# A change to a kernel

A Trainium2 kernel in raw Bass. Each change is traced through the code before it is run; then its result is given, and at the end why.

## The inputs

From the reference program:

~~~python
kernel_name = 'mk_decoder_preln_d1_seqx_r4_2c1977'
~~~

The reference program's inputs, by name, type and shape:

~~~text
x: float32 [4, 1024, 256]
ctx_1024: float32 [4, 64, 256]
mask_Bx1x1xS2_ik0: int32 [4, 1, 1, 64]
mask_1x1xSxS2_ik0: int32 [1, 1, 1024, 64]
L0_attn_q_proj_w: float32 [256, 256]
L0_attn_k_proj_w: float32 [256, 256]
L0_attn_v_proj_w: float32 [256, 256]
L0_attn_b_proj_w: float32 [4, 256]
L0_attn_q_conv_w: float32 [256, 4]
L0_attn_k_conv_w: float32 [256, 4]
L0_attn_v_conv_w: float32 [256, 4]
L0_attn_fir_short_w: float32 [4, 64, 3]
L0_attn_fir_long_w: float32 [4, 64, 31]
L0_attn_fg_w1: float32 [256, 448]
L0_attn_fg_b1: float32 [256]
L0_attn_fg_w2: float32 [4, 256]
L0_attn_fg_b2: float32 [4]
L0_attn_logit_temp: float32 [1]
L0_attn_o_norm_w: float32 [64]
L0_attn_o_proj_w: float32 [256, 256]
L0_xattn_Wq: float32 [256, 256]
L0_xattn_bq: float32 [256]
L0_xattn_Wk: float32 [256, 256]
L0_xattn_bk: float32 [256]
L0_xattn_Wv: float32 [256, 256]
L0_xattn_bv: float32 [256]
L0_ffn_gate_w: float32 [8, 256]
L0_ffn_lb_bias: float32 [8]
L0_ffn_expert_gate_w: float32 [8, 128, 256]
L0_ffn_expert_up_w: float32 [8, 128, 256]
L0_ffn_expert_down_w: float32 [8, 256, 128]
L0_ffn_shared_gate_w: float32 [256, 256]
L0_ffn_shared_up_w: float32 [256, 256]
L0_ffn_shared_down_w: float32 [256, 256]
~~~

## The kernel

This version passes the check below. Parts that the changes do not touch are left out, as marked.

~~~python
from contextlib import ExitStack
import numpy as np
import concourse.bass as bass
from concourse import mybir
ALU = mybir.AluOpType
ACT = mybir.ActivationFunctionType
AX = mybir.AxisListType
F32 = mybir.dt.float32
BF16 = mybir.dt.bfloat16
I32 = mybir.dt.int32
P = 128
B, L, D = 4, 1024, 256
G = 2
GT = L // G
T = GT // P
H, DH = 4, 64
HT = T * H
CK = D // P
CONV, FS, FL = 4, 3, 31
HALO = FL - 1
TAPS = 20
N_TAPS = CK * (FL - TAPS)
XH, XD, S2 = 16, 16, 64
NPAIR = XH // 2
E, EI = 8, 128
# ... lines 26 to 41 stand in the diff
                           ("fg2", CK * 4), ("o", CK * D), ("route", CK * E), ("xq", CK * D), ("xk", CK * D),
# ... lines 43 to 48 stand in the diff
        for i, n in enumerate(names):
            plan.append((n, banks[i % len(banks)]))
    for g in range(G):
        names = ["hsT0", "hsT1"] + [f"proj{j}" for j in range(6)] + ["stat"]
# ... lines 53 to 63 stand in the diff
        names += ["dmT", "logit"] + [f"sl{t}" for t in range(T)]
        names += ["oT0", "oT1", "oproj0", "oproj1"]
        ring([f"{n}.{g}" for n in names], MAIN_BANKS)
# ... lines 67 to 70 left out
        ring([f"{n}.{g}" for n in names], CROSS_BANKS)
# ... lines 72 to 74 left out
        ring([f"{n}.{g}" for n in ("x2T0", "x2T1", "route")], CROSS_BANKS)
    bank = dict(plan)
    seen = [0] * 8
    index = {}
    for n, k in plan:
        index[n] = seen[k]
        seen[k] += 1
    return bank, index, seen
# ... lines 83 to 90 stand in the diff
}
def decoder(nc, x, ctxT, pad_row, pad_col, sub, subT, const_d, param_d, weight_d, ffn_d, out, x2_d, xnT_d):
    bank_of, fill_index, fills_per_batch = psum_plan()
    es = ExitStack()
    with es:
        def sb(name, shape, dt=F32):
            return es.enter_context(nc.sbuf_tensor(name, shape, dt))
# ... lines 98 to 103 left out
        filled = [sem(f"bank{i}_filled") for i in range(8)]
        drained = [sem(f"bank{i}_drained") for i in range(8)]
        const = sb("const", [P, NCONST])
        param = sb("param", [P, NPARAM])
        wt = sb("wt", [P, NWEIGHT])
        def cst(n, rows=slice(0, P)):
            return const[rows, CONST[n][0]:CONST[n][1]]
# ... lines 111 to 119 left out
        minus_half = sb("minus_half", [P, 16])
# ... lines 121 to 134 left out
        rn = sb("rn", [P, T, 8])
        beta = sb("beta", [P, T, H])
        rb = sb("rb", [P, T, H])
        sc = sb("sc", [P, T, H])
        kvt = sb("kvt", [P, T, 512])
        Y = sb("Y", [P, HT, P])
        A = sb("A", [P, HT, P])
        attnT = sb("attnT", [P, HT, P])
# ... lines 143 to 160 stand in the diff
        h1T = A[:, 8:16, :].rearrange("p (c a) b -> p c (a b)", c=CK)
        gw = sb("gw", [P, 8, T, 4])
        gs = sb("gs", [P, 4, T])
        om = attnT[:, 0:8, :].rearrange("p (t a) b -> p t (a b)", t=T)
        oss = sb("oss", [P, HT])
        orn = sb("orn", [P, HT])
        osq = Y[:, 0:8, :].rearrange("p (t a) b -> p t (a b)", t=T)
# ... lines 168 to 189 left out
        rden = sb("rden", [P, T, NPAIR, 2])
        xo = sb("xo", [P, D])
        route = sb("route", [P, B * G * T, E])
# ... lines 193 to 199 stand in the diff
                self.eng, self.b = eng, b
            def wait(self, name, k):
                self.eng.wait_ge(sem(name), plus(self.b, SIGNALS[name], k + PRIMED.get(name, 0)))
            def filled(self, name):
                k = bank_of[name]
                self.eng.wait_ge(filled[k], plus(self.b, fills_per_batch[k], fill_index[name] + 1))
                return banks[k]
            def drained(self, name):
                k = bank_of[name]
                self.eng.wait_ge(drained[k], plus(self.b, fills_per_batch[k], fill_index[name] + 1 + 1))
            def bank_free(self, name):
                k = bank_of[name]
                self.eng.wait_ge(drained[k], plus(self.b, fills_per_batch[k], fill_index[name] + 1))
                return banks[k]
        def full(ins, name):
            ins.then_inc(filled[bank_of[name]], 1)
        def free(ins, name):
            ins.then_inc(drained[bank_of[name]], 1)
        def done(ins, name, n=1):
            counted[name] = counted.get(name, 0) + n
            ins.then_inc(sem(name), n)
        tables_loaded = sem("tables_loaded")
        w_loaded = sem("weights_loaded")
# ... lines 223 to 229 stand in the diff
            def at(self, b, g):
                self.b, self.g, self.k = b, g, 0
            def step(self, ins):
                self.k += 1
                ins.then_inc(self.sem, 1)
                return self.k
            def after(self, k):
                self.eng.wait_ge(self.sem, plus(self.b, sum(self.per), sum(self.per[:self.g]) + k))
            def link(self, ins):
                self.after(self.step(ins))
            def end(self):
                assert self.k == self.per[self.g], (self.sem, self.g, self.k)
# ... lines 242 to 246 left out
        def pipeline(eng, prep, main, cross):
            for piece in prep(0, 0).values():
                piece()
            main(0, 0, idle, prep(0, 1))
            for b in range(B - 1):
                main(b, 1, cross(b, 0), prep(b + 1, 0))
                main(b + 1, 0, cross(b, 1), prep(b + 1, 1))
# ... lines 254 to 260 stand in the diff
            return ffw[k][:, i * 768:(i + 1) * 768]
        def expert(e):
            base = expert_flat(e)
            return (base[:, 0:256].rearrange("p (c n) -> p c n", c=2),
                    base[:, 256:512].rearrange("p (c n) -> p c n", c=2), base[:, 512:768])
        fx = [Y[:, 0:8, :].rearrange("p (c a) b -> p c (a b)", c=CK),
              Y[:, 8:16, :].rearrange("p (c a) b -> p c (a b)", c=CK)]
# ... lines 268 to 274 stand in the diff
            sp.dma_start(param[:, :], param_d).then_inc(tables_loaded, 16)
            sp.dma_start(wt[:, :], weight_d).then_inc(w_loaded, 16)
            sp.dma_start(subi, sub.rearrange("(t p) k -> p t k", p=P)).then_inc(w_loaded, 16)
# ... lines 278 to 302 left out
            for g in range(G):
                load_rows(0, g)
            load_context(0)
            for b in range(B - 1):
                store_rows(b, 0, True)
                Signals(sp, b).wait("kblk_ready", 1)
                passed()
                load_context(b + 1)
# ... lines 311 to 317 stand in the diff
            store_rows(B - 1, 1, False)
            for name in ("x2_stored", "xnT_stored"):
# ... lines 320 to 323 left out
            def store_result(b, g):
                sp.wait_ge(sem("ff_y_used"), b * (G * 9) + g * 9 + 9 + 1)
# ... lines 326 to 338 left out
            sp.wait_ge(sem("y_stored"), B * G * 16)
        @block.tensor
        def _(pe):
            mm, tr = pe.matmul, pe.transpose
            ident = cst("ident")
            pe.wait_ge(tables_loaded, 16 * 2)
            pe.wait_ge(w_loaded, 16 * 3)
            pe.wait_ge(setup_dve, N_DVE_SETUP)
            pe.wait_ge(setup_pool, N_POOL_SETUP)
# ... lines 348 to 353 left out
            def cross(b, g):
# ... lines 355 to 378 left out
                def queries():
# ... lines 380 to 388 left out
                def masked_scores(t):
                    def piece():
# ... lines 391 to 394 left out
                        for c in range(CK):
                            n = f"sx{t}{c}.{g}"
                            o = s.bank_free(n)
                            ov = o[:, :].rearrange("p (h k) -> p h k", h=8)
# ... lines 399 to 439 left out
                def routing():
# ... lines 441 to 446 left out
                    at = WEIGHT["route"][0]
# ... lines 448 to 462 left out
            def prep(b, g):
# ... lines 464 to 480 left out
                def beta_logits():
                    n = f"stat.{g}"
                    o = s.bank_free(n)
                    at = WEIGHT["beta"][0]
# ... lines 485 to 488 left out
                def stat():
                    n = f"stat.{g}"
                    o = banks[bank_of[n]]
                    at = CONST["headsel"][0]
# ... lines 493 to 505 left out
            def main(b, g, x, p):
                s = Signals(pe, b)
                for t in range(T):
                    n = f"kv{t}.{g}"
                    o = s.bank_free(n)
                    tt = slice(t * P, (t + 1) * P)
# ... lines 512 to 514 left out
                    for c in range(CK):
                        last = tr(o[:, (2 + c) * P:(3 + c) * P],
                                  vT[:, c, HALO + t * P:HALO + (t + 1) * P], ident)
                    full(last, n)
                s.wait("keys_ready", 2 * g + 2)
                for t in range(T):
                    for r in range(2):
                        n = f"gram{t}{r}.{g}"
                        o = s.bank_free(n)
                        for i in range(2):
# ... lines 525 to 641 stand in the diff
                        r, i = h % 2, h // 2
                        w_ = UW[:, t * H + h, 64:128]
                        mm(o[DH * r:DH * r + DH, i * P:(i + 1) * P], w_, attnT[:, t * H + h, :],
                           start=True, stop=True)
                        last = mm(o[DH * r:DH * r + DH, 256 + i * DH:256 + (i + 1) * DH], w_,
                                  kvt[:, t, h * DH:(h + 1) * DH], start=True, stop=True)
                    full(last, n)
                x["values", 1, 3]()
                n = f"gm.{g}"
                o = s.bank_free(n)
                s.wait("fir_done", 2 * g + 2)
                s.wait("tap_added", N_TAPS * (g + 1))
                for i in range(4):
                    src = (sht, lng)[i // 2]
# ... lines 656 to 658 left out
                def gate_hidden(m, i):
                    n = f"h1{'ab'[m]}.{g}"
                    o = s.bank_free(n) if i == 0 else banks[bank_of[n]]
                    if m == 0 and i == 2:
                        s.drained(f"gm.{g}")
# ... lines 664 to 668 left out
                for t in range(T):
                    s.drained(f"wa{t}.{g}")
                    if t > 0:
                        s.drained(f"state{t - 1}.{g}")
                    first = t == 0 and g == 0
                    n = f"state{t}.{g}"
                    o = s.bank_free(n)
                    for i in range(2):
                        cc = slice(i * P, (i + 1) * P)
# ... lines 678 to 702 left out
                s.wait("delta_ready", 4 * g + 4)
# ... lines 704 to 712 left out
                at = WEIGHT["fg2"][0]
# ... lines 714 to 755 left out
            for b in range(B):
                for g in range(G):
                    pe.wait_ge(sem(f"fx{g}_loaded"), b * 32 + 32)
                    def hidden(e):
                        k = b * (G * ES) + g * ES + e
                        wg_, wu_, _ = expert(e)
                        pe.wait_ge(sem("ff_h_ready"), k if (g or e > 1) else b * (G * ES) + 1)
# ... lines 763 to 769 left out
                    def down(e, srcs, slot):
                        pe.wait_ge(sem("ff_h_ready"), b * (G * ES) + g * ES + e + 2)
                        k = b * (G * 9) + g * 9 + slot
                        pe.wait_ge(sem("ff_y_used"), k if (g or slot > 1) else b * (G * 9) + 1)
# ... lines 774 to 788 left out
        def _(act):
            act.wait_ge(tables_loaded, 16 * 2)
            act.wait_ge(w_loaded, 16 * 3)
            act.wait_ge(setup_dve, N_DVE_SETUP)
            act.wait_ge(setup_pool, N_POOL_SETUP)
            act.activation(rtemp[:, 1:2], rtemp[:, 0:1], ACT.Exp, scale=-1.0).then_inc(sem("temp_exp"), 1)
            act.wait_ge(sem("temp_exp"), 1)
            act.activation(rtemp[:, 2:3], rtemp[:, 1:2], ACT.Ln, bias=cst("ones")[:, 0:1]).then_inc(sem("temp_ln"), 1)
            def evac(out_, in_, name, func=ACT.Copy, **kw):
                free(act.activation(out_, in_, func, **kw), name)
            def cross(b, g):
                s = Signals(act, b)
                def rows():
# ... lines 802 to 808 left out
                    for c in range(CK):
                        n = f"x1T{c}.{g}"
                        o = s.filled(n)
                        s.wait("xnT_stored", 16 * g)
                        evac(xnT[:, c, :], o[:, :], n)
                def probs(u, j):
# ... lines 815 to 830 left out
            def prep(b, g):
# ... lines 832 to 845 left out
                def silu(j):
                    def piece():
                        s.wait("conv_ready", 6 * g + j + 1)
                        dst = kq[:, j % 2, j // 2, :] if j < 4 else vT[:, j % 2, HALO:]
                        done(act.activation(dst, cv[:, j % 2, :], ACT.Silu), "act_ready")
                        if j == 2:
                            s.wait("act_ready", 6 * g + 2)
                            for r in range(2):
                                done(act.activation(kz[:, r, :, :], kq[:, :, 0, :], ACT.Copy,
                                                    scale=cst("headsel")[:, r:r + 1]), "keys_ready")
# ... lines 856 to 869 left out
            def main(b, g, x, p):
                s = Signals(act, b)
                for t in range(T):
# ... lines 873 to 878 stand in the diff
                        j, c = TAPS + i // CK, i % CK
                        if i >= 4:
                            s.wait("tap_added", N_TAPS * g + i - 3)
# ... lines 882 to 930 stand in the diff
                o = s.filled(n)
                evac(gmT[:, :], o[:, :], n)
                for t in range(T):
# ... lines 934 to 937 left out
                    for r in range(2):
                        rr = slice(DH * r, DH * r + DH)
# ... lines 940 to 951 left out
                s.wait("gate_ready", 2 * g + 1)
# ... lines 953 to 957 left out
                s.wait("mix_ready", g + 1)
# ... lines 959 to 971 left out
            act.wait_ge(drained[bank_of["route.1"]], B * fills_per_batch[bank_of["route.1"]] + 1)
            act.activation(coef[:, :, :], route[:, :, :], ACT.Sigmoid).then_inc(sem("route_scores"), 1)
            for b in range(B):
                for g in range(G):
                    for e in range(ES):
                        k = b * (G * ES) + g * ES + e
                        act.wait_ge(sem("ff_gate"), k + 1)
                        act.wait_ge(sem("ff_h_ready"), k if (g or e > 1) else b * (G * ES) + 1)
                        act.activation(fg[e % 2], banks[e % 2][:, :], ACT.Silu).then_inc(sem("ff_silu"), 1)
        @block.gpsimd
        def _(pool):
            n_setup = [0]
            def once(ins):
                n_setup[0] += 1
                ins.then_inc(setup_pool, 1)
                pool.wait_ge(setup_pool, n_setup[0])
            once(pool.memset(minus_half[:, :], -0.5))
# ... lines 989 to 995 stand in the diff
            once(pool.memset(UW[:, :, :], 0.0))
            once(pool.memset(Va[0:64, :, 32:33], 1.0))
            once(pool.memset(Va[64:128, :, 33:34], 1.0))
            once(pool.memset(aug[:, :], 0.0))
            once(pool.memset(MT[:, :, :, :], 0.0))
            once(pool.memset(S[:, :, :, :], 0.0))
            assert n_setup[0] == N_POOL_SETUP
# ... lines 1003 to 1005 left out
                pool.sem_inc(sem(n), 1)
            for n in PRIMED:
# ... lines 1008 to 1013 stand in the diff
                done(pool.tensor_tensor(rstd[i][:, :], rstd[i][:, :], minus_half[:, 0:T], ALU.pow),
                     f"{tag}_rstd_ready")
            def cross(b, g):
                s = Signals(pool, b)
                own_x.at(b, g)
# ... lines 1019 to 1024 left out
            def prep(b, g):
# ... lines 1026 to 1034 left out
                def rnorm():
                    s.drained(f"stat.{g}")
                    own_p.link(pool.tensor_tensor(rn[:, :, :], st[:, :, 0:8],
                                                  eps[:, 1, 0:8].unsqueeze(1).broadcast_to([P, T, 8]), ALU.add))
                    done(pool.tensor_tensor(rn[:, :, 4:8], rn[:, :, 4:8],
                                            minus_half[:, 0:4].unsqueeze(1).broadcast_to([P, T, 4]), ALU.pow),
                         "rnorm_ready")
                    own_p.end()
                return {"norm1": norm1, "squares": squares, "rnorm": rnorm}
# ... lines 1044 to 1065 stand in the diff
                    hh = slice(t * H, (t + 1) * H)
                    ins = pool.tensor_tensor(Y[:, hh, 0:64], kvt[:, t, 256:512].rearrange("p (h c) -> p h c", h=H),
                                          rb[:, t, :].unsqueeze(2).broadcast_to([P, H, DH]), ALU.mult)
                    done(ins, "rows_ready")
# ... lines 1070 to 1075 stand in the diff
                    if i >= CK:
                        s.wait("tap_added", N_TAPS * g + i - 1)
# ... lines 1078 to 1089 stand in the diff
                done(pool.tensor_tensor(orn[:, :], oss[:, :], minus_half[:, 0:HT], ALU.pow), "orms_ready")
                p["squares"]()
                p["rnorm"]()
            pipeline(pool, prep, main, cross)
        @block.vector
        def _(dve):
# ... lines 1096 to 1098 left out
            def once(ins):
                n_setup[0] += 1
                ins.then_inc(setup_dve, 1)
                dve.wait_ge(setup_dve, n_setup[0])
            once(V.tensor_copy(ident_b[:, :], cst("ident")))
            once(V.tensor_copy(ones_b[:, :], cst("ones")))
# ... lines 1105 to 1122 left out
            head, own, own_x = Steps(dve, "dve_head_step", (2,)), Steps(dve, "dve_step", DVE_MAIN), \
# ... lines 1124 to 1145 left out
            def cross(b, g):
                s = Signals(dve, b)
                step, after, link = own_x.step, own_x.after, own_x.link
# ... lines 1149 to 1249 left out
            def prep(b, g):
# ... lines 1251 to 1254 left out
                def first():
# ... lines 1256 to 1265 left out
                def conv(j):
                    def piece():
# ... lines 1268 to 1272 left out
                        for i in range(1, CONV):
                            ins = V.scalar_tensor_tensor(cv[:, j % 2, :], pre[:, j, i:i + GT], cw(i),
# ... lines 1275 to 1285 left out
            def main(b, g, x, p):
                s = Signals(dve, b)
                step, after, link = own.step, own.after, own.link
# ... lines 1289 to 1291 left out
                def fir(g, lo, hi):
                    for j in range(lo, hi):
                        for c in range(CK):
                            w_ = param[:, PARAM["fir_l"][0] + c * FL + j:PARAM["fir_l"][0] + c * FL + j + 1]
                            src = vT[:, c, j:j + GT]
                            if j == 0:
                                k = step(V.tensor_scalar(lng[:, c, :], src, w_, None, ALU.mult))
                            else:
                                after(fir_k[c])
                                ins = V.scalar_tensor_tensor(lng[:, c, :], src, w_, lng[:, c, :], ALU.mult, ALU.add)
                                if j == TAPS - 1:
                                    done(ins, "fir_begun")
                                    continue
                                k = step(ins)
                            fir_k[c] = k
                def fir_short(g):
                    for j in range(FS):
                        for c in range(CK):
                            w_ = param[:, PARAM["fir_s"][0] + c * FS + j:PARAM["fir_s"][0] + c * FS + j + 1]
                            src = vT[:, c, FL - FS + j:FL - FS + j + GT]
                            if j == 0:
                                fir_k["s", c] = step(V.tensor_scalar(sht[:, c, :], src, w_, None, ALU.mult))
                            else:
                                after(fir_k["s", c])
                                ins = V.scalar_tensor_tensor(sht[:, c, :], src, w_, sht[:, c, :], ALU.mult, ALU.add)
# ... lines 1317 to 1324 left out
                s.wait("rnorm_ready", 2 * g + 1)
                link(V.tensor_tensor(rb[:, :, :], beta[:, :, :], rn[:, :, 4:8], ALU.mult))
                done(V.tensor_tensor(sc[:, :, :], rb[:, :, :], rn[:, :, 4:8], ALU.mult), "scales_ready")
                s.wait("scales_ready", g + 1)
                for t in range(T):
                    for r in range(2):
                        n = f"gram{t}{r}.{g}"
                        o = s.filled(n)
# ... lines 1333 to 1404 stand in the diff
                    o = s.filled(n)
                    V.tensor_tensor(QeT[:, :, t * P:(t + 1) * P], kq[:, :, 1, t * P:(t + 1) * P],
                                    o[:, 0:256].rearrange("p (i c) -> p i c", i=2), ALU.subtract)
                    for r in range(2):
                        rr = slice(DH * r, DH * r + DH)
                        last = V.tensor_tensor(MT[rr, t, :, rr],
                                               cst("eye64", rr).unsqueeze(1).broadcast_to([DH, 2, DH]),
                                               o[rr, 256:384].rearrange("p (i c) -> p i c", i=2), ALU.subtract)
                    free(last, n)
                x["values", 1]()
                s.wait("rnorm_ready", 2 * g + 2)
# ... lines 1416 to 1438 left out
                s.wait("exp_ready", g + 1)
# ... lines 1440 to 1451 left out
                s.wait("gate_ready", 2 * g + 2)
                for t0 in range(0, T, 2):
                    tt = (t0, t0 + 1)
# ... lines 1455 to 1498 left out
            dve.wait_ge(drained[bank_of["route.1"]], B * fills_per_batch[bank_of["route.1"]] + 1)
# ... lines 1500 to 1570 left out
        wrong = {n: (SIGNALS.get(n), c) for n, c in counted.items() if B * SIGNALS.get(n, 0) != c}
        assert not wrong, wrong
def constants():
    c = np.zeros((P, NCONST), np.float32)
    p, q = np.arange(P)[:, None], np.arange(P)[None, :]
    def put(name, v):
        a, z = CONST[name]
        c[:, a:z] = v
# ... lines 1579 to 1593 stand in the diff
def kernel(**inputs):
    import concourse.bacc as _bacc
    from concourse import mybir as _mybir
    from concourse.bass_utils import run_bass_kernel_spmd as _run
    a = {n: np.asarray(v) for n, v in inputs.items()}
    f = np.float32
# ... lines 1600 to 1606 left out
    def spread(v):
        return np.broadcast_to(v.reshape(1, -1), (P, v.size))
# ... lines 1609 to 1638 left out
    for n, v in feeds.items():
        v = np.ascontiguousarray(v)
        arrays[n + "_in"] = v
        aps.append(nc.dram_tensor(n + "_in", v.shape, _mybir.dt.from_np(v.dtype), kind="ExternalInput").ap())
# ... lines 1643 to 1648 left out
~~~

## The check

Each version is built for the chip and then run in the instruction-level simulator with its race detector on. The run must end, and the outputs must be finite and agree with the reference within bounds. A version can fail by a data race, a semaphore race, a deadlock, NaN or inf, wrong values, a read of memory that it has not written, or a refusal by the build. The simulator fills memory that was never written with NaN and refuses most reads of bytes that still belong to an earlier tile. The race detector takes semaphore waits and drains, with what follows from them, as order. Queue order serves between TensorE's matmuls and transposes, except in the row-tile case below; on another engine it does not order a compute instruction's write after an earlier compute instruction's read, whatever the distance. It also counts as data races, when nothing orders them, two engines on one PSUM bank and 32-partition quadrant, reads included; two matmuls from different row tiles of one tiling mode into one bank and quadrant; and two Pool instructions in which different Q7 cores both read or both write the same 16 partitions, the cores being counted from each operand's start partition. A wait on an engine's compute instruction covers its earlier compute instructions. Most reads of SBUF or PSUM bytes last written under another tensor's name are refused, padding included.

## Change 1, to the kernel above

~~~diff
--- before.py
+++ after.py
@@ -26,16 +26,17 @@
 ES = 10
 NEG = -1.0e9
 MIN_LOCAL = 0.05
-LEVELS = (1, 2, 4, 8, 16, 32, 64)
+QB = 32
+NQ = P // QB
+HALF = QB // 2
 def columns(spec):
     at, out = 0, {}
     for name, width in spec:
         out[name] = (at, at + width)
         at += width
     return out, at
-CONST, NCONST = columns([("ident", P), ("lower", P), ("upper", P)] + [(f"level{s}", P) for s in LEVELS]
-                        + [("eye64", DH), ("headsel", 2), ("mean_s", P), ("mean_l", P), ("ones", P),
-                           ("head16", 8), ("eye32", 32), ("before", E * E), ("past", 32)])
+CONST, NCONST = columns([("ident", P), ("lower", P), ("upper", P), ("rows32", HALF * QB)] + [("eye64", DH), ("headsel", 2), ("mean_s", P), ("mean_l", P), ("ones", P),
+                           ("head16", 8), ("before", E * E), ("past", 32)])
 PARAM, NPARAM = columns([("conv", 6 * CONV), ("fir_s", CK * FS), ("fir_l", CK * FL), ("fg_b1", CK),
                          ("bq", CK), ("bk", CK), ("bv", D), ("fg_b2", 4), ("lb", E), ("temp", 1), ("onorm", 1)])
 WEIGHT, NWEIGHT = columns([("k", CK * D), ("q", CK * D), ("v", CK * D), ("beta", CK * H), ("fg1", 4 * D),
@@ -43,6 +44,7 @@
                            ("xv", CK * D)])
 DVE_MAIN, DVE_CROSS, DVE_PREP = (63, 63), (24, 20), (24, 24)
 MAIN_BANKS, PREP_BANKS, CROSS_BANKS = (0, 1, 2), (3, 7), (4, 5, 6)
+SOLVE_BANKS = (1, 2, 3, 7)
 def psum_plan():
     plan = []
     def ring(names, banks):
@@ -53,11 +55,11 @@
         ring([f"{n}.{g}" for n in names], PREP_BANKS)
         ring([f"kv{t}.{g}" for t in range(T)], MAIN_BANKS)
         ring([f"gram{t}{i}.{g}" for t in range(T) for i in range(2)], MAIN_BANKS)
-        names = ["P1"]
-        for s in LEVELS[1:5]:
-            names += [f"P{s}", f"D{s}"]
-        names += ["P32a", "P32b", "R32a", "R32b", "T32a", "T32b", "P64a", "P64b", "R64a", "R64b"]
-        names += [f"uw{t}" for t in range(T)] + [f"wa{t}" for t in range(T)] + ["gm"]
+        ring([f"N{t}.{g}" for t in range(T)], MAIN_BANKS)
+        for t in range(T):
+            for q in range(NQ):
+                plan.append((f"solve{t}{q}.{g}", SOLVE_BANKS[t]))
+        names = [f"wa{t}" for t in range(T)] + ["gm"]
         for t in range(T):
             names += [f"state{t}", f"out{t}"]
         ring([f"{n}.{g}" for n in ("h1a", "h1b")], PREP_BANKS)
@@ -83,8 +85,8 @@
 SIGNALS = {
     "x0_loaded": 16, "x1_loaded": 16, "hs_stats_ready": 2, "hs_rstd_ready": 2, "hs_rows_ready": 2,
     "conv_ready": 12, "act_ready": 12, "keys_ready": 4, "squares_ready": 8, "rnorm_ready": 4,
-    "fir_begun": 4, "tap_ready": 2 * N_TAPS, "tap_added": 2 * N_TAPS, "fir_done": 4, "level1_ready": 8, "level_ready": 12, "rows_ready": 16, "scales_ready": 2, "compact_ready": 10,
-    "blocks_ready": 10, "inverse_ready": 2, "blocks_cleared": 4, "delta_ready": 8, "exp_ready": 2, "gate_ready": 4, "mix_ready": 2,
+    "fir_begun": 4, "tap_ready": 2 * N_TAPS, "tap_added": 2 * N_TAPS, "fir_done": 4, "gram_ready": 32, "diag_ready": 2, "units_ready": 2, "solved": 2, "diag_cleared": 8, "rows_ready": 16,
+    "scales_ready": 2, "compact_ready": 2, "blocks_ready": 2, "delta_ready": 8, "exp_ready": 2, "gate_ready": 4, "mix_ready": 2,
     "osq_ready": 2, "oms_ready": 2, "orms_ready": 2, "on_ready": 2,
     "ctx_loaded": 16 * 3, "x_stats_ready": 4, "x_rstd_ready": 4, "x_rows_ready": 4,
     "mask_ready": 2, "kblk_ready": 1, "nmx_ready": 2, "x2_ready": 2, "x2_stored": 32, "xnT_stored": 32,
@@ -143,18 +145,19 @@
         Bl = sb("Bl", [P, 2, HT, P])
         sq = Bl[:, 1, :, :].rearrange("p (a c) d -> p a (c d)", a=4)
         Tf = sb("Tf", [P, HT, P])
-        Rf = sb("Rf", [P, HT, P])
-        Rc = sb("Rc", [P, HT, 32])
-        Tc = sb("Tc", [P, HT, 32])
-        Pc = sb("Pc", [P, HT, 32])
+        NT = sb("NT", [P, HT, P])
+        diag = sb("diag", [P, QB, HT])
+        Tc = sb("Tc", [P, QB, HT])
+        units = sb("units", [P, QB, QB])
+        rows32 = sb("rows32", [P, HALF, QB])
+        rank1 = sb("rank1", [P, HALF * QB // 2])
         UW = sb("UW", [P, HT, P])
-        Pf = UW
         kz = UW[:, :, :].rearrange("p (r i a) b -> p r i (a b)", r=2, i=2)
         QeT = kq[:, :, 1, :]
         MT = sb("MT", [P, T, 2, P])
         S = sb("S", [P, 2, 2, P])
         delta = Bl[:, 0, 0:8, :].rearrange("p (t a) b -> p t (a b)", t=T)
-        taps = A[:, :, :].rearrange("p (s a) b -> p s (a b)", s=4)
+        taps = Bl[:, 1, :, :].rearrange("p (s a) b -> p s (a b)", s=4)
         gmT = A[:, 0:4, :].rearrange("p a b -> p (a b)")
         dm = sb("dm", [P, T, DH])
         dmT = A[:, 4:8, :].rearrange("p a b -> p (a b)")
@@ -193,7 +196,7 @@
         plus = (lambda b, per, k: b * per + k)
         def window(M, at, width=P):
             return M.rearrange("p a b -> p (a b)")[:, at:at + width]
-        PRIMED = {"blocks_cleared": 1, "xnT_stored": 16}
+        PRIMED = {"xnT_stored": 16}
         counted = {}
         class Signals:
             def __init__(self, eng, b):
@@ -223,7 +226,7 @@
         setup_dve = sem("setup_dve")
         setup_pool = sem("setup_pool")
         ffn_loaded = sem("ffn_weights_loaded")
-        N_DVE_SETUP, N_POOL_SETUP = 12, 14
+        N_DVE_SETUP, N_POOL_SETUP = 12, 13
         class Steps:
             def __init__(self, eng, name, per_group):
                 self.eng, self.sem, self.per = eng, sem(name), per_group
@@ -254,7 +257,7 @@
             main(B - 1, 1, cross(B - 1, 0), idle)
             for piece in cross(B - 1, 1).values():
                 piece()
-        ffw = [Bl[:, 0, :, :], Bl[:, 1, :, :], Tf[:, :, :], Rf[:, :, :], UW[:, :, :]]
+        ffw = [Bl[:, 0, :, :], Bl[:, 1, :, :], Tf[:, :, :], NT[:, :, :], UW[:, :, :]]
         ffw = [a.rearrange("p a b -> p (a b)") for a in ffw]
         def expert_flat(e):
             k, i = divmod(e, 2)
@@ -268,7 +271,7 @@
         facc = [xt[:, 0, :, :], xt[:, 1, :, :]]
         fg = [kvt[:, i, :] for i in range(2)]
         fh = [kvt[:, 2 + i, :] for i in range(2)]
-        coef = sb("coef", [P, B * G * T, E])
+        coef = diag[:, :, :].rearrange("p a b -> p (a b)")[:, 0:B * G * T * E].rearrange("p (t e) -> p t e", e=E)
         @block.sync
         def _(sp):
             sp.dma_start(const[:, :], const_d).then_inc(tables_loaded, 16)
@@ -311,7 +314,6 @@
                 store_rows(b, 1, True)
             s = Signals(sp, B - 1)
             s.drained("oproj1.1")
-            s.wait("blocks_cleared", 4)
             for e in range(ES):
                 sp.dma_start(expert_flat(e), ffn_d[:, e, :]).then_inc(ffn_loaded, 16)
             store_rows(B - 1, 0, False)
@@ -525,117 +527,43 @@
                             last = mm(o[:, i * 2 * P:(i + 1) * 2 * P], kz[:, r, i, t * P:(t + 1) * P],
                                       kq[:, i, :, t * P:(t + 1) * P], start=True, stop=True)
                         full(last, n)
-                lv = 6 * g - 1
-                n = f"P1.{g}"
-                o = s.bank_free(n)
-                at = CONST["eye32"][0]
-                for h in range(HT):
-                    if h % H == 0:
-                        s.wait("level1_ready", T * g + h // H + 1)
-                    w_ = min(P, 512 - h * 32)
-                    last = mm(o[:, h * 32:h * 32 + w_], Bl[:, 0, h, :], const[:, at:at + w_], start=True, stop=True)
-                full(last, n)
                 x["context"]()
                 x["rows"]()
-                for i, size in enumerate(LEVELS[1:5]):
-                    n = f"P{size}.{g}"
-                    o = s.bank_free(n)
-                    s.wait("level_ready", lv + 2 + i)
-                    if i == 0:
-                        s.drained(f"P1.{g}")
-                    else:
-                        s.drained(f"D{LEVELS[i]}.{g}")
-                    for h in range(HT):
-                        w_ = min(P, 512 - h * 32)
-                        last = mm(o[:, h * 32:h * 32 + w_], Bl[:, (i + 1) % 2, h, :],
-                                  window(Rc[:, :, :], h * 32, w_), start=True, stop=True)
-                    full(last, n)
-                    if i == 0:
-                        x["queries"]()
-                    s.drained(n)
-                    s.wait("blocks_ready", 5 * g + i + 1)
-                    s.wait("blocks_cleared", 2 * g)
-                    n = f"D{size}.{g}"
-                    o = s.bank_free(n)
-                    for h in range(HT):
-                        w_ = min(P, 512 - h * 32)
-                        last = mm(o[:, h * 32:h * 32 + w_], Tf[:, h, :], window(Pc[:, :, :], h * 32, w_),
-                                  start=True, stop=True)
-                    full(last, n)
-                    if i:
-                        x["scores", i - 1]()
-                s.wait("blocks_ready", 5 * g + 5)
-                s.wait("inverse_ready", g + 1)
-                halves = [("a", 0), ("b", 8)]
-                s.wait("level_ready", lv + 6)
-                def quarter(M, h, h_end, a):
-                    w_ = min(4, 2 * (h_end - h))
-                    return M.rearrange("p h (q c) -> p (h q) c", q=2)[:, 2 * h:2 * h + w_, 32 * a:32 * a + 32]
-                for i, (x_, h0) in enumerate(halves):
-                    n = f"P32{x_}.{g}"
-                    o = s.bank_free(n)
-                    for h in range(8):
-                        w_ = min(P, 512 - h * 64)
-                        last = mm(o[:, h * 64:h * 64 + w_], Bl[:, 1, h0 + h, :],
-                                  quarter(Rf[:, :, :], h0 + h, h0 + 8, 1), start=True, stop=True)
-                    full(last, n)
-                x["scores", 3]()
-                for i, (x_, h0) in enumerate(halves):
-                    s.drained(f"P32{x_}.{g}")
-                    n = f"R32{x_}.{g}"
-                    o = s.bank_free(n)
-                    for h in range(8):
-                        w_ = min(P, 512 - h * 64)
-                        last = mm(o[:, h * 64:h * 64 + w_], Tf[:, h0 + h, :],
-                                  quarter(Pf[:, :, :], h0 + h, h0 + 8, 1), start=True, stop=True)
-                    full(last, n)
+                x["queries"]()
+                for t in range(T):
+                    x["scores", t]()
                 x["maxima"]()
                 x["first", 0]()
-                for i, (x_, h0) in enumerate(halves):
-                    n = f"T32{x_}.{g}"
+                for j in range(NPAIR // 2):
+                    x["values", 0, j]()
+                x["first", 1]()
+                s.wait("blocks_ready", g + 1)
+                s.wait("diag_cleared", 4 * g + 4)
+                for t in range(T):
+                    n = f"N{t}.{g}"
                     o = s.bank_free(n)
-                    for h in range(8):
-                        w_ = min(P, 512 - h * 64)
-                        last = mm(o[:, h * 64:h * 64 + w_], Pf[:, h0 + h, :],
-                                  quarter(Tf[:, :, :], h0 + h, h0 + 8, 0), start=True, stop=True)
+                    for h in range(t * H, t * H + H):
+                        last = mm(o[:, (h % H) * P:(h % H + 1) * P], A[:, h, :], Tf[:, h, :], start=True, stop=True)
                     full(last, n)
-                    x["values", 0, i]()
-                s.wait("level_ready", lv + 7)
-                for x_, h0 in halves:
-                    s.drained(f"R32{x_}.{g}")
-                    n = f"P64{x_}.{g}"
-                    o = s.bank_free(n)
-                    for h in range(8):
-                        w_ = min(P, 512 - h * 64)
-                        last = mm(o[:, h * 64:h * 64 + w_], Bl[:, 0, h0 + h, :],
-                                  window(Rf[:, :, :], (h0 + h) * P + 64, w_), start=True, stop=True)
-                    full(last, n)
-                    x["values", 0, 2 if x_ == "a" else 3]()
-                x["first", 1]()
-                for x_, h0 in halves:
-                    s.drained(f"P64{x_}.{g}")
-                    s.drained(f"T32{x_}.{g}")
-                    n = f"R64{x_}.{g}"
-                    o = s.bank_free(n)
-                    for h in range(8):
-                        w_ = min(P, 512 - h * 64)
-                        last = mm(o[:, h * 64:h * 64 + w_], Tf[:, h0 + h, :],
-                                  window(Pf[:, :, :], (h0 + h) * P + 64, w_), start=True, stop=True)
-                    full(last, n)
-                    x["values", 1, 0 if x_ == "a" else 1]()
                 s.wait("rows_ready", 8 * g + 8)
-                for t in range(T):
-                    if t % 2 == 0:
-                        s.drained(f"R64{'ab'[t // 2]}.{g}")
-                    n = f"uw{t}.{g}"
-                    o = s.bank_free(n)
-                    for h in range(H):
-                        last = mm(o[:, h * P:(h + 1) * P], Rf[:, t * H + h, :], Y[:, t * H + h, :],
-                                  start=True, stop=True)
-                    full(last, n)
-                x["values", 1, 2]()
-                for t in range(T):
-                    s.drained(f"uw{t}.{g}")
+                for q in range(NQ):
+                    for t in range(T):
+                        n = f"solve{t}{q}.{g}"
+                        o = s.bank_free(n)
+                        if q == 1:
+                            s.drained(f"N{t}.{g}")
+                        for h in range(t * H, t * H + H):
+                            oo = o[:, (h % H) * P:(h % H + 1) * P]
+                            if q == 0:
+                                last = mm(oo, Tf[:, h, :], Y[:, h, :], start=True, stop=True)
+                            else:
+                                rr = slice(QB * (q - 1), QB * q)
+                                last = mm(oo, NT[rr, h, :], UW[rr, h, :], start=False, stop=True)
+                        full(last, n)
+                    if q < NQ - 1:
+                        x["values", 1, q]()
+                for t in range(T):
+                    s.drained(f"solve{t}{NQ - 1}.{g}")
                     n = f"wa{t}.{g}"
                     o = s.bank_free(n)
                     for h in range(H):
@@ -873,6 +801,11 @@
                     n = f"kv{t}.{g}"
                     o = s.filled(n)
                     evac(kvt[:, t, :], o[:, :], n)
+                s.wait("gram_ready", HT * g + HT)
+                for r in range(NQ):
+                    rr = slice(QB * r, QB * r + QB)
+                    last = act.activation(diag[rr, :, :], A[rr, :, rr].rearrange("p h j -> p j h"), ACT.Copy)
+                done(last, "diag_ready")
                 x["rows"]()
                 def products(lo, hi):
                     for i in range(lo, hi):
@@ -882,49 +815,27 @@
                         at = PARAM["fir_l"][0] + c * FL + j
                         done(act.activation(taps[:, i % 4, :], vT[:, c, j:j + GT], ACT.Copy,
                                             scale=param[:, at:at + 1]), "tap_ready")
-                def spread(dst, src, n):
-                    for r in range(4):
-                        rr = slice(32 * r, 32 * r + 32)
-                        last = act.activation(dst[rr, :, rr], src[rr, :, :], ACT.Copy)
-                    done(last, n)
-                for i, size in enumerate(LEVELS[1:5]):
-                    s.wait("compact_ready", 5 * g + i + 1)
-                    spread(Tf, Tc, "blocks_ready")
-                    n = f"P{size}.{g}"
+                products(0, 4)
+                for j in range(NPAIR // 2):
+                    x["probs", 0, j]()
+                s.wait("compact_ready", g + 1)
+                for r in range(NQ):
+                    rr = slice(QB * r, QB * r + QB)
+                    last = act.activation(Tf[rr, :, rr], Tc[rr, :, :].rearrange("p i h -> p h i"), ACT.Copy)
+                done(last, "blocks_ready")
+                for t in range(T):
+                    n = f"N{t}.{g}"
                     o = s.filled(n)
-                    evac(Pc[:, :, :], o[:, :].rearrange("p (h k) -> p h k", k=32), n)
-                s.drained(f"D16.{g}")
-                spread(Rf, Rc, "blocks_ready")
-                view = lambda M, h0: M[:, h0:h0 + 8, :].rearrange("p h (a c) -> p h a c", a=2)
-                for x_, h0 in (("a", 0), ("b", 8)):
-                    n = f"P32{x_}.{g}"
-                    o = s.filled(n)
-                    evac(view(Pf, h0)[:, :, :, 32:64],
-                         o[:, :].rearrange("p (h a c) -> p h a c", h=8, a=2), n)
-                s.wait("level_ready", 6 * g + 6)
-                products(0, 4)
-                for j in range(3):
-                    x["probs", 0, j]()
-                    products(4 + 2 * j, 6 + 2 * j)
-                for x_, h0 in (("a", 0), ("b", 8)):
-                    n = f"P64{x_}.{g}"
-                    if x_ == "b":
-                        products(10, 12)
-                        x["probs", 0, 3]()
-                    o = s.filled(n)
-                    s.filled(f"T32{x_}.{g}")
-                    evac(Pf[:, h0:h0 + 8, 64:128], o[:, :].rearrange("p (h c) -> p h c", h=8), n)
-                products(12, 14)
-                for j in range(3):
-                    x["probs", 1, j]()
-                    products(14 + 2 * j, 16 + 2 * j)
-                for t in range(T):
-                    n = f"uw{t}.{g}"
-                    o = s.filled(n)
-                    if t == 0:
-                        s.filled(f"R64a.{g}")
-                        s.filled(f"R64b.{g}")
-                    evac(UW[:, t * H:(t + 1) * H, :], o[:, :].rearrange("p (h c) -> p h c", h=H), n)
+                    evac(NT[:, t * H:(t + 1) * H, :], o[:, :].rearrange("p (h c) -> p h c", h=H), n, scale=-1.0)
+                for q in range(NQ):
+                    rr = slice(QB * q, QB * q + QB)
+                    for t in range(T):
+                        n = f"solve{t}{q}.{g}"
+                        o = s.filled(n)
+                        evac(UW[rr, t * H:(t + 1) * H, :], o[rr, :].rearrange("p (h c) -> p h c", h=H), n)
+                    if q < NQ - 1:
+                        x["probs", 1, q]()
+                products(4, 20)
                 products(20, N_TAPS)
                 x["probs", 1, 3]()
                 n = f"gm.{g}"
@@ -989,7 +900,6 @@
             once(pool.memset(eps[:, 0, :], 1e-5))
             once(pool.memset(eps[:, 1, :], 1e-12))
             once(pool.memset(Tf[:, :, :], 0.0))
-            once(pool.memset(Rf[:, :, :], 0.0))
             once(pool.memset(pre[:, :, :], 0.0))
             once(pool.memset(vT[:, :, :], 0.0))
             once(pool.memset(Va[:, :, :], 0.0))
@@ -1008,6 +918,7 @@
                 pool.sem_inc(sem(n), PRIMED[n])
             pool.wait_ge(setup_dve, N_DVE_SETUP)
             own_p, own_x = Steps(pool, "pool_prep_step", (2, 2)), Steps(pool, "pool_cross_step", (2, 2))
+            own = Steps(pool, "pool_step", (2 * QB - 2, 2 * QB - 2))
             def norm_scale(s, chain, i, tag, k):
                 s.wait(f"{tag}_stats_ready", k)
                 chain.link(pool.tensor_tensor(rstd[i][:, :], mv[i][:, :, 1], eps[:, 0, 0:T], ALU.add))
@@ -1044,22 +955,8 @@
             def main(b, g, x, p):
                 s = Signals(pool, b)
                 x["norm2"]()
-                for t in range(T):
-                    for r in range(2):
-                        s.drained(f"gram{t}{r}.{g}")
-                    done(pool.tensor_tensor(Bl[:, 0, t * H:(t + 1) * H, :], A[:, t * H:(t + 1) * H, :],
-                                            cst("level1").unsqueeze(1).broadcast_to([P, H, P]), ALU.mult),
-                         "level1_ready")
-                for i, size in enumerate(LEVELS[1:], 1):
-                    if i == 2:
-                        done(pool.tensor_tensor(rn[:, :, 0:4], rn[:, :, 0:4],
-                                                minus_half[:, 0:4].unsqueeze(1).broadcast_to([P, T, 4]), ALU.pow),
-                             "rnorm_ready")
-                    if i >= 2:
-                        s.filled(f"P{LEVELS[i - 2]}{'b' if LEVELS[i - 2] > 16 else ''}.{g}")
-                    done(pool.tensor_tensor(Bl[:, i % 2, :, :], A[:, :, :],
-                                            cst(f"level{size}").unsqueeze(1).broadcast_to([P, HT, P]),
-                                            ALU.mult), "level_ready")
+                own.at(b, g)
+                own.step(pool.tensor_copy(rows32[:, :, :], cst("rows32").rearrange("p (m j) -> p m j", m=HALF)))
                 s.wait("scales_ready", g + 1)
                 for t in range(T):
                     s.drained(f"kv{t}.{g}")
@@ -1070,6 +967,27 @@
                     ins = pool.tensor_tensor(Y[:, hh, 64:128], kvt[:, t, 0:256].rearrange("p (h c) -> p h c", h=H),
                                           sc[:, t, :].unsqueeze(2).broadcast_to([P, H, DH]), ALU.mult)
                     done(ins, "rows_ready")
+                s.wait("diag_ready", g + 1)
+                for r in range(NQ):
+                    rr = slice(QB * r, QB * r + QB)
+                    done(pool.memset(A[rr, :, rr], 0.0), "diag_cleared")
+                done(pool.tensor_tensor(rn[:, :, 0:4], rn[:, :, 0:4],
+                                        minus_half[:, 0:4].unsqueeze(1).broadcast_to([P, T, 4]), ALU.pow),
+                     "rnorm_ready")
+                s.wait("units_ready", g + 1)
+                own.after(1)
+                for k in range(QB - 1, 0, -1):
+                    m0 = k // 2
+                    nm = HALF - m0
+                    tmp = rank1[:, 0:nm * k].rearrange("p (m j) -> p m j", m=nm)
+                    own.link(pool.tensor_tensor(tmp, rows32[:, m0:, k].unsqueeze(2).broadcast_to([P, nm, k]),
+                                                units[:, 0:k, k].unsqueeze(1).broadcast_to([P, nm, k]), ALU.mult))
+                    ins = pool.tensor_tensor(rows32[:, m0:, 0:k], rows32[:, m0:, 0:k], tmp, ALU.subtract)
+                    if k > 1:
+                        own.link(ins)
+                    else:
+                        done(ins, "solved")
+                own.end()
                 s.wait("fir_begun", 2 * g + 2)
                 for i in range(N_TAPS):
                     s.wait("tap_ready", N_TAPS * g + i + 1)
@@ -1078,12 +996,6 @@
                     done(pool.tensor_tensor(lng[:, i % CK, :], lng[:, i % CK, :], taps[:, i % 4, :], ALU.add),
                          "tap_added")
                 s.wait("tap_added", N_TAPS * (g + 1))
-                s.drained(f"uw0.{g}")
-                for a in range(2):
-                    rr, cc = slice(64 * a + 32, 64 * a + 64), slice(64 * a, 64 * a + 32)
-                    zero = cst("upper", rr)[:, cc].unsqueeze(1).broadcast_to([32, HT, 32])
-                    done(pool.tensor_tensor(Tf[rr, :, cc], zero, zero, ALU.mult), "blocks_cleared")
-                    s.wait("blocks_cleared", 2 * g + a + 1)
                 x["norm3"]()
                 p["norm1"]()
                 s.wait("oms_ready", g + 1)
@@ -1333,72 +1245,29 @@
                         ov = o[:, :].rearrange("p (i a c) -> p i a c", i=2, a=2)
                         for i in range(2):
                             h = t * H + 2 * i + r
-                            V.scalar_tensor_tensor(A[:, h, :], ov[:, i, 0, :], sc[:, t, 2 * i + r:2 * i + r + 1],
-                                                   cst("lower"), ALU.mult, ALU.mult)
+                            done(V.scalar_tensor_tensor(A[:, h, :], ov[:, i, 0, :], sc[:, t, 2 * i + r:2 * i + r + 1],
+                                                        cst("lower"), ALU.mult, ALU.mult), "gram_ready")
                         free(V.tensor_tensor(attnT[:, t * H + r:(t + 1) * H:2, :], ov[:, :, 1, :],
                                              cst("upper").unsqueeze(1).broadcast_to([P, 2, P]), ALU.mult), n)
+                s.wait("diag_ready", g + 1)
+                done(V.transpose(units[:, :, :].rearrange("p (j a) k -> p j (a k)", j=QB),
+                                 diag[:, :, :].unsqueeze(2).broadcast_to([P, QB, 2, HT])), "units_ready")
                 x["rows2"]()
-                fir(g, 0, 1)
-                n = f"P1.{g}"
-                o = s.filled(n)
-                free(V.tensor_tensor(Rc[:, :, :], cst("eye32").unsqueeze(1).broadcast_to([P, HT, 32]),
-                                     o[:, :].rearrange("p (h k) -> p h k", k=32), ALU.subtract), n)
-                s.drained(n)
-                done(V.transpose(Tc[:, :, :].rearrange("p h k -> p (h k)"),
-                                 Rc[:, :, :].rearrange("p h k -> p (h k)")), "compact_ready")
-                fir(g, 1, 3)
+                fir(g, 0, 3)
                 x["context"]()
                 x["anykey"]()
-                for i, size in enumerate(LEVELS[1:5]):
-                    if i == 0:
-                        fir(g, 3, 6)
-                        x["queries"]()
-                    else:
-                        fir(g, (2, 6, 11, 16)[i], (0, 11, 16, TAPS)[i])
-                    n = f"D{size}.{g}"
-                    o = s.filled(n)
-                    free(V.tensor_tensor(Rc[:, :, :], Rc[:, :, :],
-                                         o[:, :].rearrange("p (h k) -> p h k", k=32), ALU.subtract), n)
-                    s.drained(n)
-                    s.wait("blocks_ready", 5 * g + i + 1)
-                    done(V.transpose(Tc[:, :, :].rearrange("p h k -> p (h k)"),
-                                     Rc[:, :, :].rearrange("p h k -> p (h k)")), "compact_ready")
-                    if i == 3:
-                        s.wait("compact_ready", 5 * g + 5)
-                        for r in range(4):
-                            rr = slice(32 * r, 32 * r + 32)
-                            last = V.tensor_copy(Tf[rr, :, rr], Tc[rr, :, :])
-                        done(last, "inverse_ready")
-                    if i:
-                        x["maxima", i - 1]()
-                x["maxima", 3]()
+                fir(g, 3, 5)
+                x["queries"]()
+                fir(g, 5, 8)
+                for t in range(T):
+                    x["maxima", t]()
+                    fir(g, 8 + 2 * t, 10 + 2 * t)
                 x["parts"]()
-                view = lambda M, h0: M[:, h0:h0 + 8, :].rearrange("p h (a c) -> p h a c", a=2)
-                for x_, h0 in (("a", 0), ("b", 8)):
-                    n = f"R32{x_}.{g}"
-                    o = s.filled(n)
-                    for a in range(2):
-                        rr = slice(64 * a, 64 * a + 32)
-                        last = V.tensor_scalar(Rf[rr, h0:h0 + 8, 64 * a + 32:64 * a + 64],
-                                               o[rr, :].rearrange("p (h a c) -> p h a c", h=8, a=2)[:, :, a, :],
-                                               -1.0, None, ALU.mult)
-                    free(last, n)
-                for x_, h0 in (("a", 0), ("b", 8)):
-                    n = f"T32{x_}.{g}"
-                    o = s.filled(n)
-                    for a in range(2):
-                        rr = slice(64 * a + 32, 64 * a + 64)
-                        last = V.tensor_scalar(Tf[rr, h0:h0 + 8, 64 * a:64 * a + 32],
-                                               o[rr, :].rearrange("p (h a c) -> p h a c", h=8, a=2)[:, :, a, :],
-                                               -1.0, None, ALU.mult)
-                    free(last, n)
-                for x_, h0 in (("a", 0), ("b", 8)):
-                    n = f"R64{x_}.{g}"
-                    o = s.filled(n)
-                    free(V.tensor_scalar(Rf[0:64, h0:h0 + 8, 64:128], o[0:64, :].rearrange("p (h c) -> p h c", h=8),
-                                         -1.0, None, ALU.mult), n)
-                    if x_ == "a":
-                        x["values", 0]()
+                s.wait("solved", g + 1)
+                done(V.transpose(Tc[:, :, :].rearrange("p i h -> p (i h)"),
+                                 rows32[:, :, :].rearrange("p m j -> p (m j)")), "compact_ready")
+                fir(g, 16, TAPS)
+                x["values", 0]()
                 fir_short(g)
                 for t in range(T):
                     n = f"wa{t}.{g}"
@@ -1579,15 +1448,15 @@
     put("ident", p == q)
     put("lower", q < p)
     put("upper", p <= q)
-    for s in LEVELS:
-        put(f"level{s}", (p // (2 * s) == q // (2 * s)) & (p // s % 2 == 1) & (q // s % 2 == 0))
+    half = p % QB // HALF
+    m, j = np.divmod(np.arange(HALF * QB)[None, :], QB)
+    put("rows32", j == 2 * m + half)
     put("eye64", p % DH == q[:, :DH])
     put("headsel", p // DH == q[:, :2])
     put("mean_s", (p % DH == q) / H)
     put("mean_l", (p % DH == q - DH) / H)
     put("ones", 1.0)
     put("head16", p // XD == q[:, :8])
-    put("eye32", p % 32 == q[:, :32])
     e, f = np.arange(E)[:, None], np.arange(E)[None, :]
     put("before", (f < e).reshape(1, -1))
     return c
~~~

### Trace

1. Hunks in order.
- Constants: `QB=32`, `NQ=4`, `HALF=16`; `level*` and `eye32` go, `rows32` (512 columns) comes.
- `SOLVE_BANKS = (1, 2, 3, 7)`; plan gains `N{t}` on banks 0,1,2,0 and four `solve{t}{q}` fills per bank.
- `SIGNALS`: `gram_ready` 32, `diag_ready`, `units_ready`, `solved` 2, `diag_cleared` 8.
- Buffers `NT`, `diag`, `Tc`, `units`, `rows32`, `rank1`; `taps` moves to `Bl[:, 1]`, alias of `sq`.
- `blocks_cleared` unprimed; Pool setup 13; `ffw` takes `NT`; `coef` aliases `diag`; Sync drops a wait.
- PE: `N` products, then the solve with `start=False`.
- ScalarE: `diag` copy, `Tf` copy, `NT` and `UW` evacuations.
- Pool: `rows32` copy, four memsets of `A`, elimination loop.
- VectorE: `gram_ready`, two transposes, new `fir` split.
- `constants()` fills `rows32`.

2. Counts. `gram_ready`: 4·2·2 = 16 per group, 32 per batch. `diag_cleared`: 4 per group. Pool steps: one copy, 31 products, 30 linked subtractions = 62 = `2 * QB - 2`. One memset removed gives 13. The `fir` ranges 0-3, 3-5, 5-8, 8-16, 16-20 cover every tap once, so 63 stands. All asserts agree.

3. Sizes. `nm * k`: k=31 gives 1·31, k=17 gives 8·17 = 136 (the largest), k=1 gives 16; `rank1` holds 256. `coef` needs 32·8 = 256 of the 512 columns of `diag` and is written by the Sigmoid under that name. Space: new small buffers 11 KiB against 6, `coef` −1 KiB, `const` −416 columns (1664 B); growth is 2432 B per partition, and the total cannot be formed. The `units` transpose pairs [128,32,32] with a broadcast [128,32,2,16], 1024 elements each; the Trainium skill does not say whether a broadcast input is accepted, so this stays an open risk.

4. Bank order. Bank 1: kv1, gram fills, N1, solve00..03, wa1. PE issues q outer, t inner, so each bank sees q = 0..3 as planned, and ScalarE drains in the same order. Banks 3 and 7: prep fills, solve, `h1a`/`h1b`; solve precedes `gate_hidden` on PE. Row tiles 0:32, 32:64, 64:96 enter one bank at q = 1, 2, 3; `s.bank_free(n)` needs the drain of q−1, which followed `s.filled`, so the row tiles are separated, and the same wait orders the read of `UW[rr]`. `s.drained(f"N{t}.{g}")` orders the read of `NT`.

5. Deadlock? Chain: PE gram → DVE `gram_ready` → ScalarE `diag_ready` → DVE `units_ready` → Pool `solved` → DVE `compact_ready` → ScalarE `blocks_ready` → PE `N`. `products(0, 4)` has no `tap_added` wait (`i >= 4`); `products(4, 20)` needs `fir_begun`, which DVE gives just after `compact_ready`. DVE runs `maxima` and `parts` before `s.wait("solved")`. The bodies of the cross pieces are left out. The printed lines form no cycle.

6. Reuse across engines. `A` memset after the ScalarE read: `s.wait("diag_ready", g + 1)`. Next gram write of `A` after the memsets: PE waited `diag_cleared` before the later gram fill. `diag` rewrite after the DVE transpose: the next `gram_ready` is a later DVE instruction. `Tc` rewrite after the ScalarE read: next `diag_ready`. `Tf` rewrite after PE reads: the chain of step 5 begins at a later PE fill. `rows32` copy after the DVE read: Pool waited `oms_ready` at the end of the previous `main`; its producer is left out. `taps` over `sq`: `rnorm` waits `drained(stat)`, DVE waits `rnorm_ready` 2g+1, ScalarE waits `gram_ready`; `p["squares"]` follows `s.wait("tap_added", N_TAPS * (g + 1))`. The dropped Sync wait guarded a `Tf` write that is gone.

7. Neighbours of the memsets on Pool, b=0, g=0. Sequence: `done(ins, "rows_ready")` for `Y[:, hh, 64:128]`, t=3; `s.wait("diag_ready", 1)`; `pool.memset(A[rr, :, rr], 0.0)` for r = 0..3; the `rn` pow. The check counts cores from the operand's start partition. The `Y` write starts at 0: core 2 writes partitions 32-47, core 3 48-63. Memset r=0 uses cores 0,1 on 0-31, the same mapping. Memset r=1 starts at 32: core 0 writes 32-47, core 1 48-63; r=2 and r=3 likewise put cores 0,1 on 64-95 and 96-127. Different cores write the same 16 partitions.

Does anything order the pair? `diag_ready` comes from ScalarE, which waited `gram_ready` 16 and PE's kv fills; DVE's last wait on Pool was `rnorm_ready` 1, raised in `prep`, before the `Y` writes. PE waits `rows_ready` only after `diag_cleared`. Pool waits on none of its own `rows_ready` increments. The Trainium skill (GPSIMD Engine Reference) states that consecutive Pool instructions are no barrier between Q7 cores. The pair is unordered. The far side is open too: the `rn[:, :, 0:4]` write follows memset r=3 with no wait on `diag_cleared`; core 6 there writes 96-111, core 0 in the memset. The removed clearing of `Tf` had both guards, the `tap_added` wait before and `s.wait("blocks_cleared", ...)` after. The bytes differ (`Y`, `A`, `rn`), yet the check's rule is worded on partitions. This is a data race in the first group.

8. Accumulation in the solve, t=0, bank 1. At q=0, h = 0..3 each run `mm(oo, Tf[:, h, :], Y[:, h, :], start=True, ...)` on columns 0, 128, 256, 384, all 128 partitions. The Trainium skill (PSUM — Partial Sum Buffer) states that a first matmul clears the written-bits of the whole bank on the quadrants it writes, and that a later matmul without that flag overwrites where the bit is clear. After h=3 only columns 384-511 carry bits. At q=1, `mm(oo, NT[rr, h, :], UW[rr, h, :], start=False, ...)` for h = 0, 1, 2 overwrites, so the `Tf`·`Y` term is lost on all partitions; h=3 adds. ScalarE then copies rows 32-63, later 64-127, into `UW` without that term. Three heads of four get finite wrong values for 96 of 128 tokens per tile.

9. Ranking. Both faults are present on every schedule. The Pool pair of step 7 is met right after the first `diag_ready`, before any solve matmul, whereas step 8 shows only in the final comparison. The forecast is a data race at the memsets of `A`; should the detector require shared bytes, wrong values from step 8 follow, and a refusal of the broadcast transpose is a smaller possibility.

Verdict before the run: it fails with a data race (chance of passing: 3 in 100).

### Result

The version failed with a data race.

~~~text
RaceCondition: Serialization hazard (Pool instruction with Q7 core 2 writing SBUF partitions 32-47 then Pool instruction with Q7 core 0 writing SBUF partitions 32-47): the earlier instruction is Pool instruction #35 and engine Pool is only synchronized with Pool instructions through #26 when the current instruction issues; two Q7 cores both reading, or both writing, the same 16 SBUF partitions at the same time can corrupt data and hang the Pool engine (seen on trn2 hardware). Make the Pool engine wait for the earlier instruction's completion before it issues the current one.
Earlier instruction:
I-7384 :  PL TensorTensor out=[dt.float32@Y_set+1600:[[2048, 128], [128, 4], [1, 64]]] in=[dt.float32@kvt_set+1536:[[2048, 128], [1, 256]], dt.float32@sc_set+12:[[16, 128], [1, 4], [0, 64]]] op=AluOpType.mult  update:S[rows_ready]++1
Current instruction:
I-7387 :  PL Memset out=[dt.float32@A_set+65568:[[2048, 32], [128, 16], [1, 32]]] mode=Const constant=0  update:S[diag_cleared]++1
~~~

## Trying a fix

Step 7 found it: #35 is the last `Y` product, core 2 on partitions 32-47; the `A` memset from 32 uses core 0, with Pool ordered only through #26. Waits are needed before and after the memsets. Step 8's bank clearing needs one `start` per bank.

~~~diff
--- before.py
+++ after.py
@@ -556,5 +556,5 @@
                             oo = o[:, (h % H) * P:(h % H + 1) * P]
                             if q == 0:
-                                last = mm(oo, Tf[:, h, :], Y[:, h, :], start=True, stop=True)
+                                last = mm(oo, Tf[:, h, :], Y[:, h, :], start=h % H == 0, stop=True)
                             else:
                                 rr = slice(QB * (q - 1), QB * q)
@@ -969,7 +969,9 @@
                     done(ins, "rows_ready")
                 s.wait("diag_ready", g + 1)
+                s.wait("rows_ready", 8 * g + 8)
                 for r in range(NQ):
                     rr = slice(QB * r, QB * r + QB)
                     done(pool.memset(A[rr, :, rr], 0.0), "diag_cleared")
+                s.wait("diag_cleared", 4 * g + 4)
                 done(pool.tensor_tensor(rn[:, :, 0:4], rn[:, :, 0:4],
                                         minus_half[:, 0:4].unsqueeze(1).broadcast_to([P, T, 4]), ALU.pow),
~~~

Both Pool waits count increments already issued by Pool, so they close both sides of the memsets without a cycle or a changed total. With one `start=True` per bank, the other three heads overwrite cleared columns and keep their bits for the later additions. The remaining risks are the broadcast transpose and an ordering hidden in left-out cross pieces; the printed chains and the block algebra hold, so a pass is more likely than not. Chance of passing: 70 in 100.

The patched version stopped with an error in the simulator.

~~~text
RuntimeError: I-366: start=False matmul into bank1 outside an open accumulation group in that PSUM bank (none started, already stopped, or the data belongs to another group): missing start=True?
~~~

### A second try, on top of the first

The run shows no Pool race any more: the message is another fault, hidden by the first. The first try's treatment of the bank fell short. It names a `start=False` matmul into bank 1, `SOLVE_BANKS[0]`, outside an open group. With `start=h % H == 0` and `stop=True`, head 0 at q = 0 opens and closes the group, and head 1 then has `start=False`; the later `NT` products come after a stop as well. The change's own lines did that from q = 1. A repair has to give each head and each q a closed group. Recomputing `Tf`·`Y` and adding the `NT` product at once does so. All 128 rows of `UW` may be contracted: the later rows hold finite `kz` values and meet exact zeros of `NT`, and no row tiles differ.

~~~diff
--- before.py
+++ after.py
@@ -555,9 +555,7 @@
                         for h in range(t * H, t * H + H):
                             oo = o[:, (h % H) * P:(h % H + 1) * P]
-                            if q == 0:
-                                last = mm(oo, Tf[:, h, :], Y[:, h, :], start=h % H == 0, stop=True)
-                            else:
-                                rr = slice(QB * (q - 1), QB * q)
-                                last = mm(oo, NT[rr, h, :], UW[rr, h, :], start=False, stop=True)
+                            last = mm(oo, Tf[:, h, :], Y[:, h, :], start=True, stop=q == 0)
+                            if q > 0:
+                                last = mm(oo, NT[:, h, :], UW[:, h, :], start=False, stop=True)
                         full(last, n)
                     if q < NQ - 1:
~~~

Every group is opened and closed on one head's columns before the next head starts, so clearing the bank's bits harms no unfinished sum. The drain wait per q still orders the `UW` reads after ScalarE's writes. `Y` and `Tf` are now read up to q = 3, before any printed rewrite. What remains is a left-out piece that reuses them, or wrong values from the broadcast transpose. Chance of passing: 77 in 100.

The patched version passed the check.

The run confirms that the two Pool waits end the core race and that the closed groups give correct values, though the patched version was not run on a chip. It cures both faults. It gives up the sum kept in PSUM across q and the 32-row products, since `Tf`·`Y` is repeated, and the overlap at the memsets. The second message names no head or q, so placing it at head 1, q = 0 is inferred. "needs one `start` per bank" is false as a need: the passing patch has `start=True` for each head. One flag per bank is still an order of flags that the chip's written-bits allow, and there `stop` has no effect; it was the simulator that refused it with `stop=True` on every matmul. For the same reason "has to give each head and each q a closed group" is too strict: the closed group is one repair that the check accepts.

## Why change 1 failed

The message supplies the deciding rule: two Q7 cores must not both read or both write the same 16 partitions unordered, whatever the bytes, and it says that the pattern can corrupt data and hang Pool, as seen on trn2. The Trainium skill (GPSIMD Engine Reference) agrees that consecutive Pool instructions are no barrier between cores. A wait on ScalarE's `diag_ready` covers no `Y` write. The `Y` writes also stand in the passing kernel, where the offset clearing of `Tf` followed `s.wait("tap_added", N_TAPS * (g + 1))` and each half of it was awaited.

The solve broke a second rule. By the Trainium skill (PSUM — Partial Sum Buffer), a sum in a bank keeps its written-bits only until the next matmul with the start flag in that bank and quadrant, so no such matmul may come while a sum there still has additions to receive. By the second message, the simulator also refuses a `start=False` matmul, written as these are, outside an open group. The solve before the change was safe from this: its matmuls all have `start=True, stop=True`, and VectorE combined the products.

The trace in hindsight. Step 7 decided the first fault and holds. Step 8 named the second, the bank clearing of the solve, and its arithmetic follows the rule of the bank. Step 9 was wrong on how it shows: not "only in the final comparison", since the simulator stops at a `start=False` matmul outside an open group, which every `NT` product of the change was after `stop=True`. So step 9's second forecast, wrong values should the Pool race not be reported, is false for this check too; the wrong values of step 8 are what a chip would give. Steps 5 and 6 rested on left-out lines, the cross pieces and the producer of `oms_ready`, and the patched version ran without a deadlock or a race there. The runs settle step 3's doubts: space sufficed and the broadcast transpose was accepted with right values.

To carry over. When a change adds a Pool instruction whose start partition differs from that of other Pool instructions, count the Q7 cores of each operand from its own start. Where two different cores both read or both write the same 16 partitions, check that a wait or an explicit drain orders the two instructions, whether the other one comes before or after and even when they touch different tensors. When several sums share one PSUM bank and quadrant, check that no `start=True` comes while another sum there is unfinished, and that every `start=False` matmul falls in an open group. Finishing each sum, from `start=True` to `stop=True`, before the next one starts meets both.
